# A change to a kernel

A Trainium2 kernel in raw Bass. Each change is traced through the code before it is run; then its result is given, and at the end why.

## The inputs

From the reference program:

~~~python
kernel_name = 'mk_adj_ffn_d1_adj_r2_58db5b'
~~~

The reference program's inputs, by name, type and shape:

~~~text
x: float32 [16, 512, 256]
adj: float32 [16, 512, 512]
L0_gnn_W1: float32 [512, 256]
L0_gnn_b1: float32 [512]
L0_gnn_gamma: float32 [512]
L0_gnn_beta: float32 [512]
L0_gnn_W2: float32 [256, 512]
L0_gnn_b2: float32 [256]
L0_ffn_router_w: float32 [256, 4]
L0_ffn_router_b: float32 [4]
L0_ffn_expert_w: float32 [4, 256, 256]
L0_ffn_expert_b: float32 [4, 256]
L0_ffn_out_w: float32 [256, 256]
L0_ffn_out_b: float32 [256]
L0_ffn_norm_w: float32 [256]
~~~

## The kernel

This version passes the check below. Parts that the changes do not touch are left out, as marked.

~~~python
from contextlib import ExitStack
import concourse.bass as bass
from concourse import mybir
ALU = mybir.AluOpType
ACT = mybir.ActivationFunctionType
F32 = mybir.dt.float32
F16 = mybir.dt.float16
BF16 = mybir.dt.bfloat16
I32 = mybir.dt.int32
X = mybir.AxisListType.X
P = 128
EPS_LN = 1e-5
# ... lines 13 to 15 left out
HS = 2.0 ** 10
WS = 2.0 ** 13
VS = 2.0 ** -19
def build(nc, x, adj, adjt, wrow, w1t, b1, gamma, beta, w2t, b2, rw, rb, ew, eb, ow, ob, nw, out):
    N, C, D = x.shape[0], adj.shape[1], x.shape[3]
    DH = w1t.shape[1]
    NE = ew.shape[1]
    CT, KD, KH = C // P, D // P, DH // P
    CG = 2
    assert (C, D, DH, NE) == (512, 256, 512, 4)
    with ExitStack() as ctx:
        def sb(name, shape, dt):
            return ctx.enter_context(nc.sbuf_tensor(name, shape, dt))
        def sem(name):
            return ctx.enter_context(nc.semaphore(name))
# ... lines 31 to 37 stand in the diff
        w2f = sb("w2f", [P, KH, D], F32)
        w2g = sb("w2g", [P, KH, D], F32)
        ewf = sb("ewf", [P, KD, NE * D], F32)
        owf = sb("owf", [P, KD, D], F32)
        rwf = sb("rwf", [P, KD, NE], F32)
        w1h, w1l = sb("w1h", [P, KD, DH], F16), sb("w1l", [P, KD, DH], F16)
        w2h, w2l = sb("w2h", [P, KH, D], F16), sb("w2l", [P, KH, D], F16)
        ewh, ewl = sb("ewh", [P, KD, NE * D], F16), sb("ewl", [P, KD, NE * D], F16)
        owh, owl = sb("owh", [P, KD, D], F16), sb("owl", [P, KD, D], F16)
        rwh, rwl = sb("rwh", [P, KD, NE], F16), sb("rwl", [P, KD, NE], F16)
        gam, bet = sb("gam", [P, KH], F32), sb("bet", [P, KH], F32)
        b1b = sb("b1b", [P, DH], F32)
# ... lines 50 to 68 left out
        ident = sb("ident", [P, P], F32)
# ... lines 70 to 74 left out
        sel = sb("sel", [P, NE, P], F16)
        wf = sb("wf", [P, N, CT], F32)
        wr1, wr2 = sb("wr1", [P, N, CT], F32), sb("wr2", [P, N, CT], F32)
        wparts = sb("wparts", [P, N, CT, 3], BF16)
# ... lines 79 to 81 left out
        h16 = sb("h16", [P, CT, C], F16)
        ht16 = sb("ht16", [P, CT, C], F16)
# ... lines 84 to 88 left out
        xsh, xsl = sb("xsh", [P, CT, D], F16), sb("xsl", [P, CT, D], F16)
        xb = sb("xb", [P, CT, D], F32)
        dmax, be = (sb(n, [P, CT], F32) for n in ("dmax", "be"))
        dsum, dclip, drec, dn, dna, dnb = (sb(n, [P, CT], F32) for n in ("dsum", "dclip", "drec", "dn", "dna", "dnb"))
        a1h, a1l = sb("a1h", [P, CT, D], F16), sb("a1l", [P, CT, D], F16)
        a2h, a2l = sb("a2h", [P, KD, C], F16), sb("a2l", [P, KD, C], F16)
        z = sb("z", [P, CT, DH], F32)
        r = sb("r", [P, CT, DH], F32)
        hbn = sb("hbn", [P, CT, 6], F32)
# ... lines 98 to 104 stand in the diff
        ybn = sb("ybn", [P, CT, 6], F32)
        ymv = sb("ymv", [P, CT, 2], F32)
        yve, yrs, ynm, ynb = (sb(n, [P, CT], F32) for n in ("yve", "yrs", "ynm", "ynb"))
        x2 = sb("x2", [P, CT, D], F32)
        x2o = sb("x2o", [P, CT, D], F32)
        xth, xtl = sb("xth", [P, KD, C], F16), sb("xtl", [P, KD, C], F16)
# ... lines 111 to 116 left out
        m16 = sb("m16", [P, CT, P], F16)
        mt16 = sb("mt16", [P, C], F16)
        comb = sb("comb", [P, KD, C], F32)
        cth, ctl = sb("cth", [P, KD, C], F16), sb("ctl", [P, KD, C], F16)
# ... lines 121 to 124 left out
        wrow_in, a_in, b_in, c_in, vb_row = (sem(n) for n in ("wrow_in", "a_in", "b_in", "c_in", "vb_row"))
        tables, wp_dn, a_max, b_max, c_max = (sem(n) for n in ("tables", "wp_dn", "a_max", "b_max", "c_max"))
        a_turn, b_turn, c_turn, a_top, b_top, c_top = (
            sem(n) for n in ("a_turn", "b_turn", "c_turn", "a_top", "b_top", "c_top"))
        table_set, a_abs, b_abs, c_abs, a_hi, b_hi, c_hi = (
            sem(n) for n in ("table_set", "a_abs", "b_abs", "c_abs", "a_hi", "b_hi", "c_hi"))
        own, a_mag, b_mag, c_mag = (sem(n) for n in ("own", "a_mag", "b_mag", "c_mag"))
        a_scale, b_scale, c_scale = (sem(n) for n in ("a_scale", "b_scale", "c_scale"))
# ... lines 133 to 146 stand in the diff
        h_made, ht_made, xs_lo, xstat, lg_dn, arg_dn, mask_dn = (
# ... lines 148 to 156 stand in the diff
            sem(n) for n in ("last_ob", "last_sum", "last_y", "last_w", "last_dn", "last_st"))
        xrs_st, yrs_st = sem("xrs_st"), sem("yrs_st")
        hrs_st = sem("hrs_st")
        rr_st = sem("rr_st")
        xn_kept, xb_x, xb_dn = sem("xn_kept"), sem("xb_x"), sem("xb_dn")
        w_cur, x2o_set, x2o_dn = sem("w_cur"), sem("x2o_set"), sem("x2o_dn")
        LAST = N - 1
        def last_silu(e):
            return (silu if e < 2 else r)[:, 2 * (e % 2):2 * (e % 2) + 2, :]
        T_E, T_XT, T_R, T_MB, T_O, T_ROW = (1, 2, 5), (5, 0), (3, 4), ((6, 7), (0, 3)), (6, 7, 4, 5), CG * P
        def steps(eng, body, tail):
            body(eng, 0, conv=True, ffn=False, late=False, prep=True)
            body(eng, 1, conv=True, ffn=True, late=False, prep=True)
            body(eng, 2, conv=True, ffn=True, late=True, prep=True)
            with eng.Fori(3, N - 1) as g:
                body(eng, g, conv=True, ffn=True, late=True, prep=True)
            body(eng, N - 1, conv=True, ffn=True, late=True, prep=False)
            tail(eng)
        block = ctx.enter_context(nc.Block())
        @block.sync
        def _(sp):
            sp.dma_start(wf[:, :, :], wrow).then_inc(wrow_in, 16)
            sp.dma_start(xin[:, :, :], x[0]).then_inc(x_in, 16)
            for dst, src in ((bet[:, :], beta), (gam[:, :], gamma),
                             (w2f[:, :, :], w2t.rearrange("(k p) f -> p k f", p=P))):
                sp.dma_start(dst, src).then_inc(b_in, 16)
            sp.dma_start(adjin[:, :, :], adj[0].rearrange("(t p) e -> p t e", p=P)).then_inc(adj_in, 16)
            for dst, src in ((w1f[:, :, :], w1t.rearrange("(k p) h -> p k h", p=P)),
                             (b1b[:, :], b1.to_broadcast([P, DH]))):
                sp.dma_start(dst, src).then_inc(a_in, 16)
            sp.dma_start(adjtin[:, :, :], adjt[0].rearrange("(t p) c -> p t c", p=P)).then_inc(adjt_in, 16)
# ... lines 188 to 193 left out
            ):
                sp.dma_start(dst, src).then_inc(c_in, 16)
            def body(sp, g, conv, ffn, late, prep):
                if prep:
                    sp.wait_ge(xn_dn, 4 * g + 4)
                    sp.dma_start(xin[:, :, :], x[g + 1]).then_inc(x_in, 16)
                    sp.wait_ge(h_made, g + 1)
                    sp.dma_start(adjin[:, :, :], adj[g + 1].rearrange("(t p) e -> p t e", p=P)).then_inc(adj_in, 16)
                    sp.wait_ge(ht_made, g + 1)
                    sp.dma_start(adjtin[:, :, :], adjt[g + 1].rearrange("(t p) c -> p t c", p=P)).then_inc(adjt_in, 16)
                if ffn:
                    f = g - 1
                    sp.wait_ge(x1_dn, 4 * f + 4)
                    sp.dma_start(out[f], x1[:, :, :]).then_inc(x1_st, 16)
                if conv:
                    sp.wait_ge(xn_dn, 4 * g + 4)
                    sp.dma_start(xb[:, :, :], xn[:, :, :]).then_inc(xn_kept, 16)
                if conv and not ffn:
                    sp.wait_ge(vb_dn, 1)
                    for part in range(3):
                        sp.dma_start(vbias[32 * part:32 * part + 1, :], vbparts[:, part, :]).then_inc(vb_row, 16)
                if ffn:
# ... lines 216 to 221 stand in the diff
                sp.wait_ge(last_dn, CG)
                sp.dma_start(out[LAST][:, 0:CG, :], xn[:, 0:CG, :]).then_inc(last_st, 16)
                for t in range(CG, CT):
                    sp.wait_ge(last_dn, t + 1)
                    sp.dma_start(out[LAST][:, t:t + 1, :], xn[:, t:t + 1, :]).then_inc(last_st, 16)
            steps(sp, body, tail)
            sp.wait_ge(out_st, 32 * LAST)
            sp.wait_ge(last_st, 16 * (1 + CG))
        @block.gpsimd
        def _(gp):
            tt = nc.gpsimd.tensor_tensor
            nc.gpsimd.memset(epsln[:, :], EPS_LN).then_inc(tables, 1)
# ... lines 234 to 236 left out
            nc.gpsimd.memset(ident[:, :], 0.0).then_inc(tables, 1)
# ... lines 238 to 247 left out
            for m in (ident16, ident):
# ... lines 249 to 265 left out
            def split_w():
# ... lines 267 to 269 left out
                tt(wr1[:, :, :], wf[:, :, :], wparts[:, :, :, 0], ALU.subtract).then_inc(wp_dn, 1)
# ... lines 271 to 273 left out
                tt(wr2[:, :, :], wr1[:, :, :], wparts[:, :, :, 1], ALU.subtract).then_inc(wp_dn, 1)
# ... lines 275 to 291 left out
            def add_x2(f):
                gp.wait_ge(x2_dn, 4 * f + 4)
# ... lines 294 to 296 left out
            def roots_y(f, s, k):
                gp.wait_ge(sq_dn, 4 * f + s.stop)
# ... lines 299 to 301 left out
            def add_yf(q, j):
                s = slice(CG * j, CG * j + CG)
                gp.wait_ge(yf_dn, 4 * q + CG * j + CG)
                if j == 0:
                    gp.wait_ge(x1_st, 16 * q + 16)
                gp.dma_start(out[q][:, s, :], yf[:, s, :], accum_op=ALU.add).then_inc(out_st, 16)
            prep_x(0, again=False)
            def body(gp, g, conv, ffn, late, prep):
                f, q = g - 1, g - 2
                if late:
                    for j in range(2):
                        add_yf(q, j)
                if prep and ffn:
                    prep_x(g + 1)
                if ffn:
                    add_x2(f)
                if conv and ffn:
                    add_x(g)
                if conv:
                    for t in range(CT):
                        root(hstat, hmv, hve, hrs, hnm, hnb, hrs_st, g, 16, 4 * t, slice(t, t + 1), 4, t + 1)
                    if not ffn:
                        add_x(g)
                        prep_x(g + 1)
                    add_b2(g)
                if ffn and prep:
                    roots_y(f, ALL, 0)
                if conv:
                    for j in range(2):
                        root(ystat, ymv, yve, yrs, ynm, ynb, yrs_st, g, 8, 4 * j, slice(CG * j, CG * j + CG), 2, j + 1)
            def tail(gp):
                gp.wait_ge(x2_dn, 4 * LAST + 4)
                gp.wait_ge(last_ob, 16)
# ... lines 335 to 348 stand in the diff
        @block.scalar
        def _(act):
            af = nc.scalar.activation
            def prep_x(g, tiles, again=True):
# ... lines 353 to 357 left out
                for t in tiles:
                    af(xn[:, t, :], xin[:, t, :], ACT.Identity, bias=xnb[:, t:t + 1],
                       scale=xrs[:, t:t + 1]).then_inc(xn_dn, 1)
            def prep_x_hi(g, again=True):
                act.wait_ge(xn_dn, 4 * g + 4)
                if again:
                    act.wait_ge(a1_rdy, 2 * g)
                af(xsh[:, :, :], xn[:, :, :], ACT.Copy, scale=XS).then_inc(xs_hi, 1)
            act.wait_ge(tables, 1)
            af(ysq[:, 0:1], epsln[:, 0:1], ACT.Silu).then_inc(table_set, 1)
            def flat3(t):
                return t[:, :, :].rearrange("p k n -> p (k n)")
            def setup_abs_a():
                act.wait_ge(a_in, 32)
                af(absbuf[:, 0, :], flat3(w1f), ACT.Abs).then_inc(a_abs, 1)
            def setup_abs_b():
                act.wait_ge(b_in, 48)
                for k in range(KH):
                    af(w2g[:, k, :], w2f[:, k, :], ACT.Copy, scale=gam[:, k:k + 1]).then_inc(b_abs, 1)
            def setup_abs_b2():
                act.wait_ge(b_abs, KH)
                af(absbuf[:, 1, :], flat3(w2g), ACT.Abs).then_inc(b_abs, 1)
# ... lines 380 to 384 left out
            def setup_abs_ew():
                act.wait_ge(c_in, 16 * 6)
                af(silu[:, :, :].rearrange("p k n -> p (k n)"), flat3(ewf), ACT.Abs).then_inc(c_abs, 1)
            def setup_abs_c():
                af(x2[:, 0:2, :], owf[:, :, :], ACT.Abs).then_inc(c_abs, 1)
                af(x2[:, 2, 0:KD * NE], flat3(rwf), ACT.Abs).then_inc(c_abs, 1)
            def setup_hi(s_scale, parts, s_hi):
                act.wait_ge(s_scale, 1)
                for full, hi, col in parts:
                    af(hi[:, :, :], full[:, :, :], ACT.Copy, scale=wsc[:, col:col + 1]).then_inc(s_hi, 1)
            def expert(act, f, i):
# ... lines 396 to 398 left out
                af(silu[:, i % 4, :], bank[E_BANK[i]][:, :], ACT.Silu, bias=ebcol[:, i:i + 1],
                   scale=ksc[:, 2:3]).then_inc(silu_dn, 1)
            def mask_copy(act, f):
                act.wait_ge(mt_rdy, f + 1)
                af(mt16[:, :], bank[MT_BANK][:, 0:256].bitcast(F16), ACT.Copy).then_inc(mt_cp, 1)
            def relu(act, g, t):
                act.wait_ge(z_dn, 4 * g + t + 1)
                af(r[:, t, :], z[:, t, :], ACT.Relu).then_inc(relu_dn, 1)
            def norm_h(act, g, t):
# ... lines 408 to 416 stand in the diff
                   ACT.Copy, scale=VS).then_inc(v_hi, 1)
            def ct_part(act, f, j):
                act.wait_ge(comb_st, 7 * f + 7)
                s = slice(256 * j, 256 * j + 256)
                af(cth[:, :, s], comb[:, :, s], ACT.Copy, scale=ksc[:, 5:6]).then_inc(ct_hi, 1)
            def squares(act, f, j):
                act.wait_ge(y_dn, 2 * f + j + 1)
                for t in range(CG * j, CG * j + CG):
                    if t > 0:
                        act.wait_ge(sq_dn, 4 * f + t)
                    af(ysq[:, :], y[:, t, :], ACT.Square, scale=D ** -0.5, accum_out=yms[:, t:t + 1]).then_inc(sq_dn, 1)
            def a1_part(act, g, j):
                act.wait_ge(be_dn, g + 1)
                act.wait_ge(a1_rdy, 2 * g + j + 1)
                for e in range(CG * j, CG * j + CG):
                    af(a1h[:, e, :], bank[A1_BANK[j]][:, D * (e % CG):D * (e % CG) + D], ACT.Copy,
                       scale=be[:, e:e + 1]).then_inc(a1_hi, 1)
            def x2_part(act, f, j):
                act.wait_ge(yrs_st, 8 * f + 4 * j + 4)
                for t in range(CG * j, CG * j + CG):
                    af(x2[:, t, :], x1[:, t, :], ACT.Identity, bias=ynb[:, t:t + 1],
                       scale=yrs[:, t:t + 1]).then_inc(x2_dn, 1)
            def body(act, g, conv, ffn, late, prep):
# ... lines 440 to 452 left out
                if ffn:
                    for j in range(2):
                        act.wait_ge(xt_rdy, 2 * f + j + 1)
                        af(xth[:, :, 256 * j:256 * j + 256],
                           bank[XT_BANK[j]][:, :].rearrange("p (k c) -> p k c", k=KD),
                           ACT.Copy, scale=XS).then_inc(xt_hi, 1)
                if conv:
                    for k in range(KD):
                        act.wait_ge(a2_rdy, 2 * g + k + 1)
                        af(a2h[:, k, :], bank[A2_BANK[k]][:, :], ACT.Copy, scale=A2S).then_inc(a2_hi, 1)
# ... lines 463 to 467 left out
                if prep and ffn:
                    prep_x(g + 1, (0, 1))
                if ffn:
                    act.wait_ge(arg_dn, f + 1)
                    af(th[:, :, :], arg[:, :, :], ACT.Tanh).then_inc(th_dn, 1)
                    expert(act, f, 1)
                if prep and ffn:
# ... lines 475 to 478 left out
                if prep and ffn:
# ... lines 480 to 489 left out
                    if ffn:
                        norm_h(act, g, 0)
                    relu(act, g, 3)
# ... lines 493 to 524 stand in the diff
                    ct_part(act, f, 1)
                if conv:
                    v_part(act, g, 1)
                if conv:
                    for e in range(CT):
                        if e % CG == 0:
                            act.wait_ge(u_rdy, 2 * g + e // CG + 1)
                        af(uh[:, e, :], bank[U_BANK[e // CG]][:, D * (e % CG):D * (e % CG) + D], ACT.Copy,
                           scale=be[:, e:e + 1]).then_inc(u_hi, 1)
# ... lines 534 to 537 left out
                if ffn and prep:
                    squares(act, f, 0)
                    squares(act, f, 1)
            def last_experts(act, h, e):
                c = slice(T_ROW * h, T_ROW * h + T_ROW)
                act.wait_ge(e_rdy, 8 * LAST + 4 * h + e + 1)
                for m in range(2):
                    i = 2 * e + m
                    b = bank[T_E[(4 * h + e) % 3]][:, T_ROW * m:T_ROW * m + T_ROW]
                    af(last_silu(e)[:, m, c], b, ACT.Silu, bias=ebcol[:, i:i + 1], scale=ksc[:, 2:3]).then_inc(silu_dn, 1)
            def last_xt(act, h):
                act.wait_ge(xt_rdy, 2 * LAST + h + 1)
                af(xth[:, :, T_ROW * h:T_ROW * h + T_ROW],
                   bank[T_XT[h]][:, :].rearrange("p (k c) -> p k c", k=KD), ACT.Copy, scale=XS).then_inc(xt_hi, 1)
            def last_tanh(act, h):
                s = slice(CG * h, CG * h + CG)
                act.wait_ge(arg_dn, LAST + h + 1)
                af(th[:, s, :], arg[:, s, :], ACT.Tanh).then_inc(th_dn, 1)
            def last_mask(act, h):
                act.wait_ge(mt_rdy, LAST + h + 1)
                af(mt16[:, T_ROW * h:T_ROW * h + T_ROW], bank[T_R[h]][:, 0:P].bitcast(F16), ACT.Copy).then_inc(mt_cp, 1)
            def last_ct(act, h):
# ... lines 560 to 562 left out
                    act.wait_ge(comb_st, 7 * LAST + 11)
                c = slice(T_ROW * h, T_ROW * h + T_ROW)
                af(cth[:, :, c], comb[:, :, c], ACT.Copy, scale=ksc[:, 5:6]).then_inc(ct_hi, 1)
            def tail(act):
# ... lines 567 to 580 stand in the diff
                last_experts(act, 1, 0)
                last_experts(act, 1, 1)
                last_ct(act, 0)
                last_experts(act, 1, 2)
                last_experts(act, 1, 3)
                last_ct(act, 1)
                for t in range(CT):
                    act.wait_ge(last_y, t + 1)
                    act.wait_ge(sq_dn, 4 * LAST + t)
                    af(ysq[:, :], y[:, t, :], ACT.Square, scale=D ** -0.5, accum_out=yms[:, t:t + 1]).then_inc(sq_dn, 1)
            steps(act, body, tail)
        @block.vector
        def _(dve):
            v = nc.vector
            TT, TS, STT = v.tensor_tensor, v.tensor_scalar, v.scalar_tensor_tensor
# ... lines 596 to 610 left out
            def prep_x_stats(g):
                dve.wait_ge(x_in, 16 * g + 16)
                for t in range(CT):
                    v.bn_stats(xbn[:, t, :], xin[:, t, :]).then_inc(xbn_dn, 1)
            def prep_x_aggr(g, again=True):
                dve.wait_ge(xbn_dn, 4 * g + 4)
# ... lines 617 to 622 left out
            def prep_x_lo(g):
                dve.wait_ge(xs_hi, g + 1)
                STT(xsl[:, :, :], xn[:, :, :], XS, xsh[:, :, :], ALU.mult, ALU.subtract).then_inc(xs_lo, 1)
# ... lines 626 to 635 left out
            def setup_lo(s_hi, n, parts, s_lo):
                dve.wait_ge(s_hi, n)
                for full, hi, lo, col in parts:
                    STT(lo[:, :, :], full[:, :, :], wsc[:, col:col + 1], hi[:, :, :], ALU.mult,
                        ALU.subtract).then_inc(s_lo, 1)
            def largest(s_turn, cols, i, s_top):
# ... lines 642 to 644 left out
                TS(topd[0:n, i, 0:n], ident[0:n, 0:n], top[0:n, i:i + 1], None, ALU.mult).then_inc(s_top, 1)
# ... lines 646 to 658 left out
            def setup_mag_b():
                dve.wait_ge(tables, 17)
                dve.wait_ge(b_abs, KH + 1)
# ... lines 662 to 666 left out
                TS(mags[:, VB:VB + 1], mags[:, VB:VB + 1], 1.0 / DH, None, ALU.mult).then_inc(b_mag, 1)
# ... lines 668 to 676 left out
            def setup_scale_b():
# ... lines 678 to 680 left out
                v.tensor_scalar(ksc[:, 1:2], pw[:, W2:W2 + 1], 1.0 / (HS * WS * VS), None, ALU.mult).then_inc(b_scale, 1)
# ... lines 682 to 688 left out
            def setup_mag_c():
                dve.wait_ge(c_abs, 3)
                v.reduce_max(mags[:, OW:OW + 1], x2[:, 0:2, :].rearrange("p k n -> p (k n)"), X)
                v.reduce_max(mags[:, RW:RW + 1], x2[:, 2, 0:KD * NE], X).then_inc(c_mag, 1)
# ... lines 693 to 716 left out
            def z_part(g, t):
                dve.wait_ge(a3_rdy, 4 * g + t + 1)
                STT(z[:, t, :], bank[A3_BANK[t]][:, :], dna[:, t:t + 1], b1b[:, :], ALU.mult, ALU.add).then_inc(z_dn, 1)
            def h_stats(g, t):
                dve.wait_ge(relu_dn, 4 * g + t + 1)
# ... lines 722 to 730 stand in the diff
                STT(vl[:, s, :], bank[V_BANK[j]][:, :].rearrange("p (t d) -> p t d", t=CG), VS, vh[:, s, :],
                    ALU.mult, ALU.subtract).then_inc(v_lo, 1)
            def ct_part(f, j):
                dve.wait_ge(ct_hi, 2 * f + j + 1)
                s = slice(256 * j, 256 * j + 256)
                STT(ctl[:, :, s], comb[:, :, s], ksc[:, 5:6], cth[:, :, s], ALU.mult, ALU.subtract).then_inc(ct_lo, 1)
            def y_part(f, j):
# ... lines 738 to 741 left out
                STT(y[:, s, :], bank[O_BANK[j]][:, :].rearrange("p (t d) -> p t d", t=CG), ksc[:, 3:4], x2o[:, s, :],
                    ALU.mult, ALU.add).then_inc(y_dn, 1)
            def a1_part(g, j):
                dve.wait_ge(a1_hi, 4 * g + CG * j + CG)
                for e in range(CG * j, CG * j + CG):
                    STT(a1l[:, e, :], bank[A1_BANK[j]][:, D * (e % CG):D * (e % CG) + D], be[:, e:e + 1], a1h[:, e, :],
                        ALU.mult, ALU.subtract).then_inc(a1_lo, 1)
            def d_vector(g):
# ... lines 750 to 757 left out
                STT(dn[:, :], dsum[:, :], 0.0, drec[:, :], ALU.is_gt, ALU.mult).then_inc(d_step, 1)
                dve.wait_ge(d_step, 6 * g + 4)
                TS(dna[:, :], dn[:, :], ksc[:, 0:1], None, ALU.mult).then_inc(d_step, 1)
            def route(f):
# ... lines 762 to 765 left out
                TT(ldf[:, :, :, :], lg[:, :, :].unsqueeze(2).to_broadcast([P, CT, NE, NE]),
                   lg[:, :, :].unsqueeze(3).to_broadcast([P, CT, NE, NE]), ALU.subtract).then_inc(r_step, 1)
                dve.wait_ge(r_step, 9 * f + 1)
                STT(flat(tie[:, :, :, :]), flat(ldf[:, :, :, :]), 0.0, flat(tri[:, :, :, :]), ALU.is_ge, ALU.mult).then_inc(r_step, 1)
                dve.wait_ge(r_step, 9 * f + 2)
                STT(flat(beat[:, :, :, :]), flat(ldf[:, :, :, :]), 0.0, flat(tie[:, :, :, :]), ALU.is_gt, ALU.max).then_inc(r_step, 1)
# ... lines 772 to 774 left out
                STT(lsel[:, :, :], rank[:, :, :], 1.5, lg[:, :, :], ALU.is_lt, ALU.mult).then_inc(r_step, 1)
# ... lines 776 to 780 left out
            def make_mask(f):
# ... lines 782 to 784 left out
                STT(mask[:, :, :], rank[:, :, :], 1.5, wt[:, :, :], ALU.is_lt, ALU.mult).then_inc(r_step, 1)
# ... lines 786 to 788 left out
                TT(m16[:, :, NE:2 * NE], mask[:, :, :], m16[:, :, 0:NE], ALU.subtract).then_inc(mask_dn, 1)
            def finish(q, tiles, last, again):
                if again and tiles[0] == 0:
                    dve.wait_ge(out_st, 32 * q)
                for t in tiles:
                    dve.wait_ge(rr_st, 2 * q + (4 if last and t >= CG else 2))
                    STT(yf[:, t, :], y[:, t, :], yrr[:, t:t + 1], nwb[:, :], ALU.mult, ALU.mult).then_inc(yf_dn, 1)
# ... lines 796 to 819 left out
            def body(dve, g, conv, ffn, late, prep):
# ... lines 821 to 853 left out
                if ffn:
                    for j in range(2):
                        dve.wait_ge(xt_hi, 2 * f + j + 1)
                        s = slice(256 * j, 256 * j + 256)
                        STT(xtl[:, :, s], bank[XT_BANK[j]][:, :].rearrange("p (k c) -> p k c", k=KD), XS,
                            xth[:, :, s], ALU.mult, ALU.subtract).then_inc(xt_lo, 1)
# ... lines 860 to 865 left out
                if conv:
                    dve.wait_ge(a2_hi, 2 * g + 1)
                    STT(a2l[:, 0, :], bank[A2_BANK[0]][:, :], A2S, a2h[:, 0, :], ALU.mult,
                        ALU.subtract).then_inc(a2_lo, 1)
                    dve.wait_ge(a2_hi, 2 * g + 2)
                    STT(a2l[:, 1, :], bank[A2_BANK[1]][:, :], A2S, a2h[:, 1, :], ALU.mult,
                        ALU.subtract).then_inc(a2_lo, 1)
# ... lines 873 to 884 left out
                if conv:
                    h_stats(g, 0)
                    dve.wait_ge(hbn_dn, 4 * g + 1)
# ... lines 888 to 894 left out
                    dve.wait_ge(hbn_dn, 4 * g + 2)
# ... lines 896 to 898 left out
                    if not ffn:
                        setup_lo(b_hi, 1, ((w2g, w2h, w2l, W2),), b_lo)
# ... lines 901 to 903 left out
                if conv:
                    dve.wait_ge(hbn_dn, 4 * g + 3)
                    v.memset(spare[:, :], 0.0)
                    h_aggr(g, 2)
                    h_stats(g, 3)
# ... lines 909 to 937 stand in the diff
                    if not ffn:
                        prep_x_stats(g + 1)
                        prep_x_aggr(g + 1)
# ... lines 941 to 947 left out
                if prep and ffn:
                    prep_x_lo(g + 1)
                if ffn and prep:
                    y_part(f, 0)
                if conv:
                    for e in range(CT):
                        if e % CG == 0:
                            dve.wait_ge(u_hi, 4 * g + e + CG)
                        STT(ul[:, e, :], bank[U_BANK[e // CG]][:, D * (e % CG):D * (e % CG) + D],
                            be[:, e:e + 1], uh[:, e, :], ALU.mult, ALU.subtract).then_inc(u_lo, 1)
                if ffn and prep:
                    y_part(f, 1)
                if prep:
# ... lines 961 to 963 left out
            def last_route(h):
# ... lines 965 to 970 left out
                TT(ldf[:, s, :, :], lg[:, s, :].unsqueeze(2).to_broadcast([P, CG, NE, NE]),
                   lg[:, s, :].unsqueeze(3).to_broadcast([P, CG, NE, NE]), ALU.subtract).then_inc(r_step, 1)
                dve.wait_ge(r_step, step + 1)
                STT(flat(tie[:, s, :, :]), flat(ldf[:, s, :, :]), 0.0, flat(tri[:, s, :, :]), ALU.is_ge, ALU.mult).then_inc(r_step, 1)
                dve.wait_ge(r_step, step + 2)
                STT(flat(beat[:, s, :, :]), flat(ldf[:, s, :, :]), 0.0, flat(tie[:, s, :, :]), ALU.is_gt, ALU.max).then_inc(r_step, 1)
# ... lines 977 to 979 left out
                STT(lsel[:, s, :], rank[:, s, :], 1.5, lg[:, s, :], ALU.is_lt, ALU.mult).then_inc(r_step, 1)
# ... lines 981 to 985 left out
            def last_mask(h):
                s = slice(CG * h, CG * h + CG)
                step = 9 * LAST + 9 * h
                dve.wait_ge(th_dn, LAST + h + 1)
                TS(wt[:, s, :], th[:, s, :], 0.5, 0.5, ALU.mult, ALU.add).then_inc(r_step, 1)
                dve.wait_ge(r_step, step + 7)
                STT(mask[:, s, :], rank[:, s, :], 1.5, wt[:, s, :], ALU.is_lt, ALU.mult).then_inc(r_step, 1)
                dve.wait_ge(r_step, step + 8)
                v.tensor_copy(m16[:, s, 0:NE], mask[:, s, :]).then_inc(r_step, 1)
                dve.wait_ge(r_step, step + 9)
                TT(m16[:, s, NE:2 * NE], mask[:, s, :], m16[:, s, 0:NE], ALU.subtract).then_inc(mask_dn, 1)
            def last_xt(h):
                c = slice(T_ROW * h, T_ROW * h + T_ROW)
                dve.wait_ge(xt_hi, 2 * LAST + h + 1)
                STT(xtl[:, :, c], bank[T_XT[h]][:, :].rearrange("p (k c) -> p k c", k=KD), XS, xth[:, :, c],
                    ALU.mult, ALU.subtract).then_inc(xt_lo, 1)
# ... lines 1002 to 1013 left out
            def last_ct(h):
                c = slice(T_ROW * h, T_ROW * h + T_ROW)
                dve.wait_ge(ct_hi, 2 * LAST + h + 1)
                STT(ctl[:, :, c], comb[:, :, c], ksc[:, 5:6], cth[:, :, c], ALU.mult, ALU.subtract).then_inc(ct_lo, 1)
            def last_sum_y(h):
# ... lines 1019 to 1022 left out
                for t in range(CG * h, CG * h + CG):
                    STT(y[:, t, :], bank[T_O[t]][:, 0:D], ksc[:, 3:4], xin[:, t, :], ALU.mult, ALU.add).then_inc(last_y, 1)
# ... lines 1025 to 1028 left out
            def last_out(h):
                dve.wait_ge(last_w, h + 1)
                dve.wait_ge(rr_st, 2 * LAST + 2 * h + 2)
                for t in range(CG * h, CG * h + CG):
                    STT(xn[:, t, :], xb[:, t, :], yrr[:, t:t + 1], x1[:, t, :], ALU.mult, ALU.add).then_inc(last_dn, 1)
            def tail(dve):
# ... lines 1035 to 1039 left out
                y_part(LAST - 1, 1)
                last_xt(0)
                last_route(0)
                last_xt(1)
# ... lines 1044 to 1054 stand in the diff
                last_weigh(1, 2)
                last_add(2)
                last_weigh(1, 3)
                last_add(3)
# ... lines 1059 to 1065 left out
            steps(dve, body, tail)
        @block.tensor
        def _(pe):
            mm = nc.tensor.matmul
            def three(outp, lh, ll, rh, rl, first, last):
                mm(outp, lh, rh, start=first, stop=False)
                mm(outp, lh, rl, start=False, stop=False)
                return mm(outp, ll, rh, start=False, stop=last)
            def beta_w2():
                pe.wait_ge(b_in, 48)
                for m in range(D // P):
                    for k in range(KH):
                        ins = mm(bank[6][:, m:m + 1], w2f[:, k, :].rearrange("p (n m) -> p m n", m=D // P)[:, m, :], bet[:, k:k + 1],
                                 start=(k == 0), stop=(k == KH - 1))
                ins.then_inc(bw_rdy, 1)
            def turn_mags(s_mag, cols, i, s_turn):
                pe.wait_ge(s_mag, 1)
                nc.tensor.transpose(bank[5][0:cols.stop - cols.start, P * i:P * i + P], mags[:, cols],
                                    ident[:, :]).then_inc(s_turn, 1)
# ... lines 1085 to 1088 left out
            def expert_half(f, i):
# ... lines 1090 to 1093 left out
                for k in range(KD):
                    ins = three(bank[E_BANK[i]][:, :], ewh[:, k, P * i:P * i + P], ewl[:, k, P * i:P * i + P],
                                xth[:, k, :], xtl[:, k, :], k == 0, k == KD - 1)
                ins.then_inc(e_rdy, 1)
            def transposed_mask(f):
                pe.wait_ge(mask_dn, f + 1)
                for t in range(CT):
                    ins = nc.tensor.transpose(bank[MT_BANK][:, 0:256].bitcast(F16)[:, P * t:P * t + P],
                                              m16[:, t, :], ident16[:, :])
                ins.then_inc(mt_rdy, 1)
            def mask_rows(f, e, g, conv):
                if e == 0:
                    pe.wait_ge(mt_cp, f + 1)
                if e < 2 and conv:
                    pe.wait_ge(z_dn, 4 * g + e + 2)
# ... lines 1109 to 1129 stand in the diff
            def out_product(f, j):
                pe.wait_ge(ct_lo, 2 * f + j + 1)
                for t in range(CG * j, CG * j + CG):
                    b = bank[O_BANK[j]][:, D * (t % CG):D * (t % CG) + D]
                    for k in range(KD):
                        ins = three(b, cth[:, k, P * t:P * t + P], ctl[:, k, P * t:P * t + P], owh[:, k, :], owl[:, k, :],
# ... lines 1136 to 1152 left out
            def a2_half(g, half, ffn):
                pe.wait_ge(a1_lo, 4 * g + CG * half + CG)
                if half == 0 and ffn:
                    pe.wait_ge(u_lo, 4 * g)
                    pe.wait_ge(x1_dn, 4 * (g - 1) + 2)
# ... lines 1158 to 1165 left out
            def body(pe, g, conv, ffn, late, prep):
                f = g - 1
                if conv:
# ... lines 1169 to 1171 left out
                    if late:
                        pe.wait_ge(y_dn, 2 * (g - 1))
                    for e in range(CT):
                        for k in range(CT):
                            ins = mm(bank[DEG_BANK][:, DEG][:, e:e + 1], h16[:, k, P * e:P * e + P], one16[:, :],
                                     start=(k == 0), stop=(k == CT - 1))
# ... lines 1178 to 1185 stand in the diff
                        for k in range(CT):
                            mm(b, h16[:, k, P * e:P * e + P], xsh[:, k, :], start=(k == 0), stop=False)
                            ins = mm(b, h16[:, k, P * e:P * e + P], xsl[:, k, :], start=False, stop=(k == CT - 1))
# ... lines 1189 to 1194 left out
                    if ffn:
                        pe.wait_ge(x1_dn, 4 * g)
# ... lines 1197 to 1206 left out
                if ffn:
                    for j in range(2):
                        pe.wait_ge(x2_dn, 4 * f + CG * j + CG)
# ... lines 1210 to 1218 left out
                if ffn:
# ... lines 1220 to 1227 left out
                    if not late:
# ... lines 1229 to 1231 left out
                if conv:
                    if not ffn:
                        pe.wait_ge(a_lo, 1)
                    for t in range(CT):
                        for k in range(KD):
                            if t == 0:
                                pe.wait_ge(a2_lo, 2 * g + k + 1)
                            ins = three(bank[A3_BANK[t]][:, :], a2h[:, k, P * t:P * t + P], a2l[:, k, P * t:P * t + P],
                                        w1h[:, k, :], w1l[:, k, :], k == 0, k == KD - 1)
                        ins.then_inc(a3_rdy, 1)
# ... lines 1242 to 1245 left out
                if ffn:
                    expert_half(f, 2)
                    mask_rows(f, 0, g, conv)
                    expert_half(f, 3)
                    mask_rows(f, 1, g, conv)
# ... lines 1251 to 1259 stand in the diff
                    expert_half(f, 7)
                if conv and not ffn:
                    pe.wait_ge(b_lo, 1)
# ... lines 1263 to 1271 stand in the diff
                        turn_mags(c_mag, slice(EX, RW + 1), 2, c_turn)
                    v_tile(g, 3)
                    if not ffn:
                        spread_max(c_top, 4, 2, c_max)
                if ffn and prep:
                    out_product(f, 0)
                if conv:
                    incidence(g, U_BANK, h16, vh, vl, v_lo, 2, u_rdy)
                if ffn and prep:
                    out_product(f, 1)
                if conv:
                    incidence(g, B3_BANK, ht16, uh, ul, u_lo, 4, b3_rdy)
            def last_turn(h):
                pe.wait_ge(x2_dn, 4 * LAST + CG * h + CG)
                for k in range(KD):
                    for t in range(CG):
                        ins = nc.tensor.transpose(bank[T_XT[h]][:, 256 * k + P * t:256 * k + P * t + P],
                                                  x2[:, CG * h + t, P * k:P * k + P], ident[:, :])
# ... lines 1290 to 1298 left out
            def last_experts(h, e):
                u = 4 * h + e
                c = slice(T_ROW * h, T_ROW * h + T_ROW)
                if u < 3:
                    pe.wait_ge(x1_dn, 4 * N)
# ... lines 1304 to 1342 left out
            def tail(pe):
# ... lines 1344 to 1405 left out
~~~

## The check

Each version is built for the chip and then run in the instruction-level simulator with its race detector on. The run must end, and the outputs must be finite and agree with the reference within bounds. A version can fail by a data race, a semaphore race, a deadlock, NaN or inf, wrong values, a read of memory that it has not written, or a refusal by the build. The simulator fills memory that was never written with NaN and refuses most reads of bytes that still belong to an earlier tile.

## Change 1, to the kernel above

~~~diff
--- before.py
+++ after.py
@@ -31,7 +31,7 @@
         bank = [ctx.enter_context(nc.psum_tensor(f"bank{i}", [P, 512], F32)) for i in range(8)]
         A1_BANK, D_BANK, A2_BANK, DEG_BANK = (0, 3), 2, (4, 1), 7
         DEG = slice(64, 64 + CT)
-        A3_BANK, HNT_BANK, V_BANK, U_BANK, B3_BANK = (0, 3, 4, 1), (2, 0, 2, 0), (1, 2), (3, 4), (1, 2)
+        A3_BANK, V_BANK, U_BANK, B3_BANK = (0, 3, 4, 1), (1, 2), (3, 4), (1, 2)
         XT_BANK, R_BANK, E_BANK, O_BANK = (5, 6), 7, (5, 6, 7, 5, 6, 7, 5, 6), (6, 7)
         MT_BANK, MB_BANK = 2, (3, 4, 3, 4)
         w1f = sb("w1f", [P, KD, DH], F32)
@@ -98,7 +98,7 @@
         hmv = sb("hmv", [P, CT, 2], F32)
         hve, hrs, hnm, hnb = (sb(n, [P, CT], F32) for n in ("hve", "hrs", "hnm", "hnb"))
         hn = sb("hn", [P, CT, DH], F32)
-        hnth, hntl = sb("hnth", [P, CT, KH * P], F16), sb("hntl", [P, CT, KH * P], F16)
+        hnp, hnt = sb("hnp", [P, CT, 2 * DH], F16), sb("hnt", [P, CT, 2 * KH, P], F16)
         vh, vl = sb("vh", [P, CT, D], F16), sb("vl", [P, CT, D], F16)
         uh, ul = sb("uh", [P, CT, D], F16), sb("ul", [P, CT, D], F16)
         x1 = sb("x1", [P, CT, D], F32)
@@ -133,14 +133,14 @@
         a_lo, b_lo, c_lo, vb_dn = (sem(n) for n in ("a_lo", "b_lo", "c_lo", "vb_dn"))
         bw_rdy = sem("bw_rdy")
         x_in, adj_in, adjt_in, x1_st, out_st = sem("x_in"), sem("adj_in"), sem("adjt_in"), sem("x1_st"), sem("out_st")
-        deg_rdy, a3_rdy, hnt_rdy = sem("deg_rdy"), sem("a3_rdy"), sem("hnt_rdy")
+        deg_rdy, a3_rdy = sem("deg_rdy"), sem("a3_rdy")
         a1_rdy, a2_rdy, v_rdy, u_rdy, b3_rdy = (sem(n) for n in ("a1_rdy", "a2_rdy", "v_rdy", "u_rdy", "b3_rdy"))
         xt_rdy, o_rdy = sem("xt_rdy"), sem("o_rdy")
         d_rdy, lg_rdy, mt_rdy = sem("d_rdy"), sem("lg_rdy"), sem("mt_rdy")
         mb_rdy = sem("mb_rdy")
         e_rdy = sem("e_rdy")
-        a1_hi, relu_dn, hn_dn, hnt_hi, u_hi, x2_dn, sq_dn, xn_dn = (
-            sem(n) for n in ("a1_hi", "relu_dn", "hn_dn", "hnt_hi", "u_hi", "x2_dn", "sq_dn", "xn_dn"))
+        a1_hi, relu_dn, hn_dn, hnp_hi, u_hi, x2_dn, sq_dn, xn_dn = (
+            sem(n) for n in ("a1_hi", "relu_dn", "hn_dn", "hnp_hi", "u_hi", "x2_dn", "sq_dn", "xn_dn"))
         a2_hi, v_hi, xt_hi, ct_hi = (sem(n) for n in ("a2_hi", "v_hi", "xt_hi", "ct_hi"))
         xs_hi, th_dn, mt_cp = sem("xs_hi"), sem("th_dn"), sem("mt_cp")
         silu_dn = sem("silu_dn")
@@ -148,9 +148,9 @@
             sem(n) for n in ("h_made", "ht_made", "xs_lo", "xstat", "lg_dn", "arg_dn", "mask_dn"))
         d_step = sem("d_step")
         r_step = sem("r_step")
-        a1_lo, z_dn, hbn_dn, hstat, hnt_lo, u_lo, x1_dn, ybn_dn, xbn_dn, yf_dn = (
-            sem(n) for n in ("a1_lo", "z_dn", "hbn_dn", "hstat", "hnt_lo", "u_lo", "x1_dn", "ybn_dn", "xbn_dn", "yf_dn"))
-        ystat, be_max, be_dn = sem("ystat"), sem("be_max"), sem("be_dn")
+        a1_lo, z_dn, hbn_dn, hstat, hnp_lo, u_lo, x1_dn, ybn_dn, xbn_dn, yf_dn = (
+            sem(n) for n in ("a1_lo", "z_dn", "hbn_dn", "hstat", "hnp_lo", "u_lo", "x1_dn", "ybn_dn", "xbn_dn", "yf_dn"))
+        ystat, be_max, be_dn, hnt_in = sem("ystat"), sem("be_max"), sem("be_dn"), sem("hnt_in")
         a2_lo, v_lo, xt_lo, ct_lo, y_dn = (sem(n) for n in ("a2_lo", "v_lo", "xt_lo", "ct_lo", "y_dn"))
         comb_st = sem("comb_st")
         last_ob, last_sum, last_y, last_w, last_dn, last_st = (
@@ -216,6 +216,12 @@
                     if late:
                         sp.wait_ge(y_dn, 2 * f)
                     sp.dma_start(x2o[:, :, :], ob).then_inc(x2o_set, 16)
+                if conv:
+                    for t in range(CT):
+                        sp.wait_ge(hnp_lo, 4 * g + t + 1)
+                        if ffn and t == 0:
+                            sp.wait_ge(v_rdy, 2 * g)
+                        sp.dma_start_transpose(hnt[:, t, :, :], hnp[:, t, :]).then_inc(hnt_in, 16)
             def tail(sp):
                 sp.wait_ge(xn_dn, 4 * N)
                 sp.dma_start(xin[:, :, :], ob).then_inc(last_ob, 16)
@@ -335,14 +341,14 @@
                 tt(spare_p[:, :], mone[:, 0:1], mone[:, 0:1], ALU.mult)
                 gp.dma_start(xin[:, :, :], x2[:, :, :], accum_op=ALU.add).then_inc(x2o_dn, 16)
                 roots_y(LAST - 1, ALL, 0)
-                for j in range(2):
-                    add_yf(LAST - 1, j)
                 s = slice(0, T_ROW)
                 for e in range(1, NE):
                     gp.wait_ge(comb_st, 7 * LAST + e + 1)
                     if e > 1:
                         gp.wait_ge(last_sum, e - 1)
                     tt(comb[:, :, s], comb[:, :, s], last_silu(e)[:, :, s], ALU.add).then_inc(last_sum, 1)
+                for j in range(2):
+                    add_yf(LAST - 1, j)
                 for j in range(2):
                     roots_y(LAST, slice(CG * j, CG * j + CG), 2 * j)
             steps(gp, body, tail)
@@ -408,9 +414,11 @@
                 act.wait_ge(hrs_st, 16 * g + 4 * t + 4)
                 af(hn[:, t, :], r[:, t, :], ACT.Identity, bias=hnb[:, t:t + 1],
                    scale=hrs[:, t:t + 1]).then_inc(hn_dn, 1)
-            def hnt_part(act, g, t):
-                act.wait_ge(hnt_rdy, 4 * g + t + 1)
-                af(hnth[:, t, :], bank[HNT_BANK[t]][:, :], ACT.Copy, scale=HS).then_inc(hnt_hi, 1)
+            def hn_high(act, g, t):
+                act.wait_ge(hn_dn, 4 * g + t + 1)
+                if t == 0:
+                    act.wait_ge(hnt_in, 64 * g)
+                af(hnp[:, t, 0:DH], hn[:, t, :], ACT.Copy, scale=HS).then_inc(hnp_hi, 1)
             def v_part(act, g, j):
                 act.wait_ge(v_rdy, 2 * g + j + 1)
                 af(vh[:, CG * j:CG * j + CG, :], bank[V_BANK[j]][:, :].rearrange("p (t d) -> p t d", t=CG),
@@ -493,32 +501,27 @@
                 if ffn:
                     expert(act, f, 3)
                 if conv:
+                    hn_high(act, g, 0)
                     norm_h(act, g, 1)
                 if ffn:
                     expert(act, f, 4)
                 if conv:
-                    if not ffn:
-                        hnt_part(act, g, 0)
+                    hn_high(act, g, 1)
                     norm_h(act, g, 2)
                     if not ffn:
                         setup_abs_c()
                 if ffn:
                     expert(act, f, 5)
                 if conv:
-                    if ffn:
-                        hnt_part(act, g, 0)
-                    else:
-                        hnt_part(act, g, 1)
+                    hn_high(act, g, 2)
                     norm_h(act, g, 3)
-                if conv:
-                    if ffn:
-                        hnt_part(act, g, 1)
                 if ffn:
                     expert(act, f, 6)
+                if conv:
+                    hn_high(act, g, 3)
+                if ffn:
                     expert(act, f, 7)
                 if conv:
-                    hnt_part(act, g, 2)
-                    hnt_part(act, g, 3)
                     v_part(act, g, 0)
                 if ffn:
                     ct_part(act, f, 0)
@@ -567,14 +570,14 @@
                 x2_part(act, LAST, 0)
                 last_xt(act, 0)
                 x2_part(act, LAST, 1)
-                last_xt(act, 1)
                 squares(act, LAST - 1, 0)
                 squares(act, LAST - 1, 1)
+                last_tanh(act, 0)
+                last_xt(act, 1)
                 last_experts(act, 0, 0)
-                last_tanh(act, 0)
                 last_experts(act, 0, 1)
+                last_mask(act, 0)
                 last_tanh(act, 1)
-                last_mask(act, 0)
                 last_experts(act, 0, 2)
                 last_experts(act, 0, 3)
                 last_mask(act, 1)
@@ -722,9 +725,9 @@
                 v.bn_stats(hbn[:, t, :], r[:, t, :]).then_inc(hbn_dn, 1)
             def h_aggr(g, t):
                 v.bn_aggr(hmv[:, t, :], hbn[:, t, :]).then_inc(hstat, 1)
-            def hnt_part(g, t):
-                dve.wait_ge(hnt_hi, 4 * g + t + 1)
-                STT(hntl[:, t, :], bank[HNT_BANK[t]][:, :], HS, hnth[:, t, :], ALU.mult, ALU.subtract).then_inc(hnt_lo, 1)
+            def hn_low(g, t):
+                dve.wait_ge(hnp_hi, 4 * g + t + 1)
+                STT(hnp[:, t, DH:2 * DH], hn[:, t, :], HS, hnp[:, t, 0:DH], ALU.mult, ALU.subtract).then_inc(hnp_lo, 1)
             def v_part(g, j):
                 dve.wait_ge(v_hi, 2 * g + j + 1)
                 s = slice(CG * j, CG * j + CG)
@@ -909,29 +912,28 @@
                     dve.wait_ge(hbn_dn, 4 * g + 4)
                     v.memset(spare[:, :], 0.0)
                     h_aggr(g, 3)
-                    if not ffn:
-                        hnt_part(g, 0)
+                    hn_low(g, 0)
+                    if not ffn:
                         setup_mag_ew()
                 if ffn:
                     combine(f, 1)
+                if conv:
+                    hn_low(g, 1)
+                if ffn:
                     combine_sum(f, 1)
-                if conv and ffn:
-                    hnt_part(g, 0)
+                if conv:
+                    hn_low(g, 2)
+                    if not ffn:
+                        setup_mag_c()
                 if ffn:
                     combine(f, 2)
                 if conv:
-                    hnt_part(g, 1)
-                    if not ffn:
-                        setup_mag_c()
+                    hn_low(g, 3)
                 if ffn:
                     combine_sum(f, 2)
                     combine(f, 3)
-                if conv:
-                    hnt_part(g, 2)
-                if ffn:
                     combine_sum(f, 3)
                 if conv:
-                    hnt_part(g, 3)
                     if not ffn:
                         largest(c_turn, slice(EX, RW + 1), 2, c_top)
                     v_part(g, 0)
@@ -1044,11 +1046,11 @@
                 last_mask(0)
                 last_route(1)
                 last_mask(1)
-                finish(LAST - 1, (0, 1), False, True)
-                finish(LAST - 1, (2, 3), False, False)
                 for e in range(NE):
                     last_weigh(0, e)
+                finish(LAST - 1, (0, 1), False, True)
                 last_weigh(1, 0)
+                finish(LAST - 1, (2, 3), False, False)
                 last_weigh(1, 1)
                 last_add(1)
                 last_ct(0)
@@ -1109,21 +1111,14 @@
                 if e >= 2:
                     pe.wait_ge(comb_st, 7 * f + e - 1)
                 mm(bank[MB_BANK[e]][:, :], sel[:, e, :], mt16[:, :], start=True, stop=True).then_inc(mb_rdy, 1)
-            def transposed_h(g, t):
-                pe.wait_ge(hn_dn, 4 * g + t + 1)
-                if t >= 2:
-                    pe.wait_ge(hnt_lo, 4 * g + t - 1)
-                for k in range(KH):
-                    ins = nc.tensor.transpose(bank[HNT_BANK[t]][:, P * k:P * k + P], hn[:, t, P * k:P * k + P], ident[:, :])
-                ins.then_inc(hnt_rdy, 1)
             def v_tile(g, t):
-                pe.wait_ge(hnt_lo, 4 * g + t + 1)
+                pe.wait_ge(hnt_in, 16 * (4 * g + t + 1))
                 if t == 0:
                     pe.wait_ge(z_dn, 4 * g + 4)
                 b = bank[V_BANK[t // CG]][:, D * (t % CG):D * (t % CG) + D]
                 mm(b, ones[:, :], vbias[:, :], start=True, stop=False)
                 for k in range(KH):
-                    ins = three(b, hnth[:, t, P * k:P * k + P], hntl[:, t, P * k:P * k + P], w2h[:, k, :], w2l[:, k, :],
+                    ins = three(b, hnt[:, t, k, :], hnt[:, t, KH + k, :], w2h[:, k, :], w2l[:, k, :],
                                 False, k == KH - 1)
                 if t % CG == CG - 1:
                     ins.then_inc(v_rdy, 1)
@@ -1178,8 +1173,6 @@
                     ins.then_inc(deg_rdy, 1)
                     pe.wait_ge(xs_lo, g + 1)
                     for e in range(CT):
-                        if ffn and e == 0:
-                            pe.wait_ge(hnt_lo, 4 * g)
                         if ffn and e == CG:
                             pe.wait_ge(u_lo, 4 * (g - 1) + 2)
                         b = bank[A1_BANK[e // CG]][:, D * (e % CG):D * (e % CG) + D]
@@ -1251,9 +1244,6 @@
                     expert_half(f, 4)
                     expert_half(f, 5)
                     mask_rows(f, 2, g, conv)
-                if conv:
-                    transposed_h(g, 0)
-                    transposed_h(g, 1)
                 if ffn:
                     expert_half(f, 6)
                     mask_rows(f, 3, g, conv)
@@ -1263,9 +1253,7 @@
                     pe.wait_ge(vb_row, 48)
                 if conv:
                     v_tile(g, 0)
-                    transposed_h(g, 2)
                     v_tile(g, 1)
-                    transposed_h(g, 3)
                     v_tile(g, 2)
                 if conv:
                     if not ffn:
~~~

### Trace

1. The hunks in order.
   - Banks: `HNT_BANK` (2,0,2,0) goes.
   - Buffers: `hnth`/`hntl` become `hnp` [128,4,1024] and `hnt` [128,4,8,128], both F16.
   - Semaphores: `hnt_rdy` goes, `hnt_hi`/`hnt_lo` become `hnp_hi`/`hnp_lo`, and `hnt_in` is new.
   - sync: four `dma_start_transpose` per step, each adding 16 to `hnt_in`.
   - gpsimd tail: `add_yf(LAST - 1, j)` moves behind the `comb` sums.
   - scalar: `hn_high` replaces `hnt_part`, and calls are re-placed.
   - scalar tail: `last_xt`, `last_tanh` and `last_mask` change places.
   - vector: `hn_low` replaces `hnt_part`, with new places.
   - vector tail: `finish` moves behind `last_weigh`.
   - tensor: `transposed_h` goes, `v_tile` waits on `hnt_in`, and a `hnt_lo` wait before A1 goes.

2. Space and layout. The old pair took 2 × 4 × 512 × 2 = 8192 bytes per partition. The new pair takes 16384, a growth of 8 KiB. The full total cannot be formed, since several allocations are left out. For layout, tile t is a [128,1024] source whose column block k becomes `hnt[:, t, k, :]`. `hn_high` fills columns 0..511, blocks 0..3. `hn_low` fills 512..1023, blocks 4..7. `v_tile` takes `hnt[:, t, k, :]` and `hnt[:, t, KH + k, :]`, high and low with the same k. The values agree with the old split.

3. Legality of the transpose. It is issued from `sp`, the dtype is 2-byte, the partition count is 128, and the destination is SBUF with tile starts at multiples of 2048 bytes relative to the tensor. The Trainium skill's DMA page asks for a hardware queue, a 2-byte dtype, partitions in multiples of 16 and 32-byte alignment. Its warning about two transposing streams does not bite in the printed lines, where only `sp` transposes.

4. Reuse of `hn` and `hnp`. Can `norm_h(g, t)` overwrite `hn` while `hn_low(g-1, t)` reads it? The scalar engine passed `act.wait_ge(v_rdy, 2 * g + j + 1)` in the previous step. That increment follows the `hnt_in` total, whose DMAs were issued after `hnp_lo`. So the read is over. For `hnp`, `hn_high` at t = 0 does `act.wait_ge(hnt_in, 64 * g)`. At g = 1 that is 64, the sum of all four DMAs of step 0, and step 1's DMAs cannot yet be issued because they need `hnp_lo`. Only the complete sum meets it.

5. Reuse of `hnt`. At t = 0 `sp.wait_ge(v_rdy, 2 * g)` holds back the first transpose until both `v_rdy` increments of every earlier step; g = 0 has no earlier reader. The later tiles follow on the same queue.

6. Now the reader in `v_tile`: `pe.wait_ge(hnt_in, 16 * (4 * g + t + 1))`. For g = 0 the thresholds are 16, 32, 48, 64. What keeps transpose 1 from incrementing before transpose 0 is complete? The issuing loop is `sp.wait_ge(hnp_lo, 4 * g + t + 1)` and then the DMA. Nothing in it waits for `hnt_in`. `hnp_lo` reaches 2 when the vector engine finishes `hn_low(0, 1)`, which depends on `hnp_hi` and not on the DMA. So transposes 0 and 1 can be in flight together.

7. The DMA page says a DMA posts its 16 as separate increments by engines that finish independently, and that two DMAs in flight sharing one semaphore let "sem ≥ 16·(k+1)" pass before DMA k has landed. With transpose 0 at 12 and transpose 1 at 4, the value is 16, and `v_tile(0, 0)` reads `hnt[:, 0, ...]` with part unwritten. The middle trip g = 3 has the same shape: thresholds 208, 224, 240, 256 from a base of 192. Only the fourth threshold, the full total, is exact. Does queue order rescue it? The same page says completion is not FIFO per issuing engine, so it does not.

8. Do the visible uses elsewhere have this shape? `a_in` is waited at 32 and `b_in` at 48, both whole sums; `vb_row` at 48 is three DMAs. The `x_in` load for g+1 waits on `xn_dn`, which follows the previous load. The partial thresholds of `hnt_in` are the exception.

9. Banks after the removal. `v_tile` at t = 2 writes bank 2, used before by MT. `mask_rows` at e = 0 has waited for `mt_cp`. Bank 1 is A3's fourth bank, covered by `pe.wait_ge(z_dn, 4 * g + 4)`. The dropped `pe.wait_ge(hnt_lo, 4 * g)` before A1 guarded bank 0 from transposes that no longer exist, and A3's read of bank 0 is covered by the same `z_dn` wait.

10. Deadlock in the body. Vector order is `hn_low(0)`, combine 1, `hn_low(1)`, sum 1, `hn_low(2)`, combine 2, `hn_low(3)`, sum 2, combine 3, sum 3. `hn_high(3)` sits behind expert 6, whose `silu` slot 2 held experts of combine 1, already issued earlier. `mask_rows` 2 and 3 wait for `comb_st` 7f+1 and 7f+2, reached by combine 0 and combine 1, as before. On `sp`, the waits before the transposes are `xn_dn`, `h_made`, `ht_made`, `x1_dn` of f, `vb_dn` and older `y_dn`; no printed line makes these depend on this step's `v_tile`. The producers of `h_made` and `vb_dn` are left out.

11. Tail. gpsimd's sums need `comb_st` from `last_weigh(0, e)`, now ahead of `finish`, so the swap on both engines matches. `add_yf` still precedes `roots_y(LAST, ...)`, so `yrr` is not replaced before `finish` reads it. On scalar, `last_tanh(0)` now precedes the first experts and needs `last_route(0)`. Vector does that before `last_xt(1)`, so it does not need the delayed scalar `last_xt(1)` directly. The tensor tail is left out, so its order cannot be checked.

12. Weighing. Reuse, banks, layout and the printed waits hold. The one fault that follows from printed lines is the intermediate `hnt_in` threshold, which increments of a later, unordered transpose can help meet from step 0 on. The detector is expected to name it as a semaphore race. A data race on `hnt` is the same flaw seen from memory. A pass would require the simulator to treat DMAs on one queue as completing in order.

Verdict before the run: it fails with a semaphore race (chance of passing: 27 in 100).

### Result

The version failed with a semaphore race.

~~~text
SemaphoreRace: SP (I-82) increments semaphore 192:hnt_in from 16 to 32 and is not ordered after PE (I-2655)'s wait for it >= 16, which can be met by SP (I-80) (incremented it to 16) and also by this update: on hardware the wait may pass after either.
~~~

## Trying a fix

Steps 6 and 7 found this fault: SP's I-80 is transpose 0, I-82 is transpose 1, and PE's I-2655 is the wait for 16 in `v_tile(0, 0)`. Each tile needs a count only its own transpose can raise. Four semaphores supply it; `v_rdy` already orders their reuse.

~~~diff
--- before.py
+++ after.py
@@ -151,5 +151,6 @@
         a1_lo, z_dn, hbn_dn, hstat, hnp_lo, u_lo, x1_dn, ybn_dn, xbn_dn, yf_dn = (
             sem(n) for n in ("a1_lo", "z_dn", "hbn_dn", "hstat", "hnp_lo", "u_lo", "x1_dn", "ybn_dn", "xbn_dn", "yf_dn"))
-        ystat, be_max, be_dn, hnt_in = sem("ystat"), sem("be_max"), sem("be_dn"), sem("hnt_in")
+        ystat, be_max, be_dn = sem("ystat"), sem("be_max"), sem("be_dn")
+        hnt_in = [sem(f"hnt_in{t}") for t in range(CT)]
         a2_lo, v_lo, xt_lo, ct_lo, y_dn = (sem(n) for n in ("a2_lo", "v_lo", "xt_lo", "ct_lo", "y_dn"))
         comb_st = sem("comb_st")
@@ -222,5 +223,5 @@
                         if ffn and t == 0:
                             sp.wait_ge(v_rdy, 2 * g)
-                        sp.dma_start_transpose(hnt[:, t, :, :], hnp[:, t, :]).then_inc(hnt_in, 16)
+                        sp.dma_start_transpose(hnt[:, t, :, :], hnp[:, t, :]).then_inc(hnt_in[t], 16)
             def tail(sp):
                 sp.wait_ge(xn_dn, 4 * N)
@@ -417,6 +418,5 @@
             def hn_high(act, g, t):
                 act.wait_ge(hn_dn, 4 * g + t + 1)
-                if t == 0:
-                    act.wait_ge(hnt_in, 64 * g)
+                act.wait_ge(hnt_in[t], 16 * g)
                 af(hnp[:, t, 0:DH], hn[:, t, :], ACT.Copy, scale=HS).then_inc(hnp_hi, 1)
             def v_part(act, g, j):
@@ -1113,5 +1113,5 @@
                 mm(bank[MB_BANK[e]][:, :], sel[:, e, :], mt16[:, :], start=True, stop=True).then_inc(mb_rdy, 1)
             def v_tile(g, t):
-                pe.wait_ge(hnt_in, 16 * (4 * g + t + 1))
+                pe.wait_ge(hnt_in[t], 16 * g + 16)
                 if t == 0:
                     pe.wait_ge(z_dn, 4 * g + 4)
~~~

Each semaphore gains 16 per step. Its next increment follows SP's wait on `v_rdy` at 2g, hence PE's wait; the scalar wait at 16g precedes `hnp_hi`, `hnp_lo` and that step's transpose. Three more semaphores are needed; the failing one was number 192, so the limit of 256 is likely kept. The main risk is a fault hidden behind the first, in the reordered tail, whose tensor part is left out. Chance of passing: 72 in 100.

The patched version passed the check.

The pass confirms the cure: tile t's wait now counts transposes of tile t alone. It bears out the forecast on the semaphore count and the reordered tail, in the simulator; the patched version was not run on a chip. No printed overlap is given up; three semaphores are added. "Each tile needs a count only its own transpose can raise" is too strong: an `sp` wait for the preceding total before each transpose would also order the increments.

## Why change 1 failed

The deciding rule is that a wait for at least a count is safe from an uncounted increment if that increment is ordered after the wait, or after the increments that the wait counted. Between two transposes of a step `sp` waits only for `hnp_lo`, which gives neither. The Trainium skill's DMA page supplies the hardware ground.

Before the change, `v_tile` waited for `hnt_lo`, which the vector engine's own instructions raised in order.

A run of the failing version on a chip could go wrong: the page reports stale reads on trn2 from this pattern. The matmul could read `hnt` before tile 0 has landed; no run of this kernel on a chip is shown.

The trace in hindsight. The forecast was right, and steps 6 and 7 decided it. At g = 3 the base is 192 and the thresholds are 208, 224, 240, 256, as stated. `64 * g` at g = 1 is 64, the full sum, so step 4's count stands. Space recounts to 8192 and 16384 bytes. Step 5's `v_rdy` wait stays in the patched version, where it also orders each semaphore's next increment after the wait in `v_tile`. Step 11 left the tensor tail open, and step 10 the producers of `h_made` and `vb_dn`; the patched version ran without a deadlock in the simulator, which speaks for those orders without proving them. Its pass settles space and the transpose's build.

To carry over. When several DMAs in flight raise one semaphore, check every wait below their full sum: it is sound only if every increment that it does not count is ordered after that wait or after the increments it counted. Giving each in-flight slot its own semaphore, with its reuse ordered, supplies this.
